# First raw Bass version of the two-sided feature network: ring-buffered float32r split matmul with looped engines, clip, and three small dense layers

A Trainium2 kernel in raw Bass, reviewed for correctness before it was run.

## The reference

~~~python
import numpy as np
import jax
import jax.numpy as jnp
def _softmax(x, axis=-1):
    return jax.nn.softmax(x, axis=axis)
def _gelu(x):
    return jax.nn.gelu(x, approximate=True)
def _silu(x):
    return jax.nn.silu(x)
def _sigmoid(x):
    return jax.nn.sigmoid(x)
def _layernorm(x, axis=-1, eps=1e-05):
    m = jnp.mean(x, axis=axis, keepdims=True)
    v = jnp.var(x, axis=axis, keepdims=True)
    return (x - m) / jnp.sqrt(v + eps)
def _scatter_add(tgt, idx, src, axis=0):
    return tgt.at[idx].add(src)
def _segment_sum(src, seg, n):
    return jax.ops.segment_sum(src, seg, n)
kernel_name = 'mk_rec_standalone_d1_rec_r8_4dcdac'
def setup_inputs(seed: int=0):
    np.random.seed(seed)
    _w = jnp.asarray
    def _rec_inputs():
        import jax
        import jax.numpy as jnp
        _rk = jax.random.key(seed)
        r_white_features = jax.random.uniform(jax.random.fold_in(_rk, 1), (512, 5120), jnp.float32, 0.0, 1)
        r_black_features = jax.random.uniform(jax.random.fold_in(_rk, 2), (512, 5120), jnp.float32, 0.0, 1)
        r_side_to_move = jnp.ones((512,), jnp.float32)
        return (r_white_features, r_black_features, r_side_to_move)
    r_white_features, r_black_features, r_side_to_move = _rec_inputs()
    def _L0_rec_setup():
        import jax, jax.numpy as jnp
        import numpy as np
        B = 512
        IN = 5120
        H = 256
        key = jax.random.key(seed)
        ks = jax.random.split(key, 10)
        white_features = jax.random.uniform(ks[0], (B, IN), dtype=jnp.float32)
        black_features = jax.random.uniform(ks[1], (B, IN), dtype=jnp.float32)
        side_to_move = jnp.ones((B,), dtype=jnp.float32)
        W_ft = 0.1 * jax.random.normal(ks[2], (H, IN), dtype=jnp.float32)
        def xavier(k, shape):
            fan_out, fan_in = shape
            std = float(np.sqrt(2.0 / (fan_in + fan_out)))
            return std * jax.random.normal(k, shape, dtype=jnp.float32)
        W1 = xavier(ks[3], (32, 2 * H))
        b1 = jnp.zeros((32,), jnp.float32)
        W2 = xavier(ks[4], (32, 32))
        b2 = jnp.zeros((32,), jnp.float32)
        W3 = xavier(ks[5], (1, 32))
        b3 = jnp.zeros((1,), jnp.float32)
        return {'white_features': white_features, 'black_features': black_features, 'side_to_move': side_to_move, 'W_ft': W_ft, 'W1': W1, 'b1': b1, 'W2': W2, 'b2': b2, 'W3': W3, 'b3': b3}
    _L0_rec_all = _L0_rec_setup()
    _L0_rec_in = {k: v for k, v in _L0_rec_all.items() if k in ('W_ft', 'W1', 'b1', 'W2', 'b2', 'W3', 'b3')}
    del _L0_rec_all
    return {'r_white_features': r_white_features, 'r_black_features': r_black_features, 'r_side_to_move': r_side_to_move, 'L0_rec_W_ft': _L0_rec_in['W_ft'], 'L0_rec_W1': _L0_rec_in['W1'], 'L0_rec_b1': _L0_rec_in['b1'], 'L0_rec_W2': _L0_rec_in['W2'], 'L0_rec_b2': _L0_rec_in['b2'], 'L0_rec_W3': _L0_rec_in['W3'], 'L0_rec_b3': _L0_rec_in['b3']}
def reference(r_white_features, r_black_features, r_side_to_move, L0_rec_W_ft, L0_rec_W1, L0_rec_b1, L0_rec_W2, L0_rec_b2, L0_rec_W3, L0_rec_b3):
    import jax
    import jax.numpy as jnp
    def _L0_rec_ref(white_features, black_features, side_to_move, W_ft, W1, b1, W2, b2, W3, b3):
        import jax, jax.numpy as jnp
        import numpy as np
        B = 512
        IN = 5120
        H = 256
        wh = jnp.clip(white_features @ W_ft.T, 0.0, 1.0)
        bh = jnp.clip(black_features @ W_ft.T, 0.0, 1.0)
        x = jnp.concatenate([wh, bh], axis=1)
        x = jax.nn.relu(x @ W1.T + b1)
        x = jax.nn.relu(x @ W2.T + b2)
        evaluation = x @ W3.T + b3
        return evaluation * side_to_move[:, None]
    y = _L0_rec_ref(r_white_features, r_black_features, r_side_to_move, L0_rec_W_ft, L0_rec_W1, L0_rec_b1, L0_rec_W2, L0_rec_b2, L0_rec_W3, L0_rec_b3)
    return y
_drawn_inputs = setup_inputs
def setup_inputs(seed=0):
    import zlib
    import numpy as np
    out = dict(_drawn_inputs(seed))
    spreads = {'r_side_to_move': (1.0, 0.2), 'L0_rec_b1': (0.0, 0.1), 'L0_rec_b2': (0.0, 0.1)}
    factors = {}
    for name, (base, spread) in spreads.items():
        noise = np.random.default_rng([zlib.crc32(name.encode()), seed]).standard_normal(out[name].shape)
        drawn = base * np.exp(spread * noise) if base else spread * noise
        out[name] = jnp.asarray(drawn.astype(out[name].dtype))
    for name, factor in factors.items():
        out[name] = (out[name] * factor).astype(out[name].dtype)
    return out
~~~

## The kernel

A first version; none has passed the check yet.

The kernel multiplies both sides' features by one shared weight matrix. It streams 40 contraction tiles through an eight-slot ring in which each row packs the weights and both feature sets. ScalarE rounds each tile to a float32r high part and VectorE forms the float32r remainder, so three fast products (high·high, high·low, low·high) recover nearly fp32 accuracy. Zero matmuls open the four accumulators, so the looped products never need a start flag. The last four tiles are ordered by accumulator, so that clipping and the first dense layer overlap the remaining products.

~~~python
import concourse.bass as bass
from concourse import mybir
from contextlib import ExitStack
P = 128
BATCH = 512
IN = 5120
H = 256
L = 32
SIDES = 2
KT = IN // P
HB = H // P
ROW = H + SIDES * BATCH
RING = 8
TURNS = KT // RING
GROUPED = 4
HALF = BATCH // 2
def feature_net_kernel(
    nc: bass.Bass,
    packed: bass.AP,
    side_to_move: bass.AP,
    w1t: bass.AP,
    b1: bass.AP,
    w2t: bass.AP,
    b2: bass.AP,
    w3t: bass.AP,
    b3: bass.AP,
    out: bass.AP,
):
    f32 = mybir.dt.float32
    f32r = mybir.dt.float32r
    ALU = mybir.AluOpType
    ACT = mybir.ActivationFunctionType
    assert KT % RING == 0 and GROUPED <= RING
    packed_v = packed.rearrange("(p t) n -> p t n", t=KT)
    ctx = ExitStack()
    with ctx:
        def sb(name, shape, dt=f32):
            return ctx.enter_context(nc.sbuf_tensor(name, shape, dt))
        def bank(name):
            return ctx.enter_context(nc.psum_tensor(name, [P, BATCH], f32))
        def sem(name):
            return ctx.enter_context(nc.semaphore(name))
        raw = sb("raw", [P, RING, ROW])
        high = sb("high", [P, RING, ROW], f32r)
        low = sb("low", [P, RING, ROW], f32r)
        zeros = sb("zeros", [P, BATCH], f32)
        zeros_r = sb("zeros_r", [P, BATCH], f32r)
        clipped = sb("clipped", [P, SIDES * HB, BATCH])
        w1_sb = sb("w1_sb", [P, SIDES * HB, L])
        w2_sb = sb("w2_sb", [L, L])
        w3_sb = sb("w3_sb", [L, 1])
        b1_sb = sb("b1_sb", [L, 1])
        b2_sb = sb("b2_sb", [L, 1])
        b3_sb = sb("b3_sb", [1, 1])
        stm_sb = sb("stm_sb", [1, BATCH])
        l1_sb = sb("l1_sb", [L, BATCH])
        l2_sb = sb("l2_sb", [L, BATCH])
        out_sb = sb("out_sb", [1, BATCH])
        acc = [bank(f"acc{g}") for g in range(SIDES * HB)]
        l1_ps = [bank(f"l1_ps{c}") for c in range(2)]
        l2_ps = [bank(f"l2_ps{c}") for c in range(2)]
        l3_ps = [acc[0], acc[1]]
        raw_loaded = [sem(f"raw_loaded{s}") for s in range(RING)]
        high_ready = sem("high_ready")
        low_ready = sem("low_ready")
        tile_used = sem("tile_used")
        params_loaded = sem("params_loaded")
        zeros_set = sem("zeros_set")
        zeros_ready = sem("zeros_ready")
        group_done = sem("group_done")
        clip_done = sem("clip_done")
        l1_done = sem("l1_done")
        l1_relu = sem("l1_relu")
        l2_done = sem("l2_done")
        l2_relu = sem("l2_relu")
        l3_done = sem("l3_done")
        row_done = sem("row_done")
        out_stored = sem("out_stored")
        block = ctx.enter_context(nc.Block())
        def half(c):
            return slice(c * HALF, (c + 1) * HALF)
        @block.sync
        def _(sync):
            for s in range(RING):
                sync.dma_start(raw[:, s, :], packed_v[:, s, :]).then_inc(raw_loaded[s], 16)
            params = [(w1_sb[:, :, :], w1t.rearrange("(g p) j -> p g j", p=P)), (w2_sb[:, :], w2t),
                      (w3_sb[:, :], w3t), (b1_sb[:, :], b1), (b2_sb[:, :], b2), (b3_sb[:, :], b3),
                      (stm_sb[:, :], side_to_move)]
            for dst, src in params:
                sync.dma_start(dst, src).then_inc(params_loaded, 16)
            with sync.Fori(1, TURNS) as turn:
                for s in range(RING):
                    sync.wait_ge(low_ready, (turn - 1) * RING + s + 1)
                    sync.dma_start(raw[:, s, :],
                                   packed_v[:, bass.ds(turn * RING + s, 1), :].rearrange("p t n -> p (t n)")
                                   ).then_inc(raw_loaded[s], 16)
            sync.wait_ge(row_done, 2)
            sync.dma_start(out, out_sb[:, :]).then_inc(out_stored, 16)
            sync.wait_ge(out_stored, 16)
        @block.gpsimd
        def _(gpsimd):
            nc.gpsimd.memset(zeros[:, :], 0.0).then_inc(zeros_set, 1)
        @block.scalar
        def _(act):
            act.wait_ge(zeros_set, 1)
            nc.scalar.activation(zeros_r[:, :], zeros[:, :], ACT.Copy).then_inc(zeros_ready, 1)
            for s in range(RING):
                act.wait_ge(raw_loaded[s], 16)
                nc.scalar.activation(high[:, s, :], raw[:, s, :], ACT.Copy).then_inc(high_ready, 1)
            with act.Fori(1, TURNS) as turn:
                for s in range(RING):
                    act.wait_ge(raw_loaded[s], 16 * (turn + 1))
                    act.wait_ge(tile_used, (turn - 1) * RING + s + 1)
                    nc.scalar.activation(high[:, s, :], raw[:, s, :], ACT.Copy).then_inc(high_ready, 1)
            act.wait_ge(params_loaded, 16 * 7)
            for c in range(2):
                act.wait_ge(l1_done, c + 1)
                nc.scalar.activation(l1_sb[:, half(c)], l1_ps[c][0:L, 0:HALF], ACT.Relu,
                                     bias=b1_sb[:, :]).then_inc(l1_relu, 1)
        @block.vector
        def _(dve):
            def split_low(s):
                nc.vector.tensor_tensor(low[:, s, :], raw[:, s, :], high[:, s, :].bitcast(f32),
                                        ALU.subtract).then_inc(low_ready, 1)
            for s in range(RING):
                dve.wait_ge(high_ready, s + 1)
                split_low(s)
            with dve.Fori(1, TURNS) as turn:
                for s in range(RING):
                    dve.wait_ge(high_ready, turn * RING + s + 1)
                    split_low(s)
            dve.wait_ge(params_loaded, 16 * 7)
            for g in range(SIDES * HB):
                dve.wait_ge(group_done, g + 1)
                for c in range(2):
                    nc.vector.tensor_scalar(clipped[:, g, half(c)], acc[g][:, half(c)], 0.0, 1.0,
                                            ALU.max, ALU.min).then_inc(clip_done, 1)
            for c in range(2):
                dve.wait_ge(l2_done, c + 1)
                nc.vector.tensor_scalar(l2_sb[:, half(c)], l2_ps[c][0:L, 0:HALF], b2_sb[:, :], 0.0,
                                        ALU.add, ALU.max).then_inc(l2_relu, 1)
            for c in range(2):
                dve.wait_ge(l3_done, c + 1)
                nc.vector.scalar_tensor_tensor(out=out_sb[:, half(c)], in0=l3_ps[c][0:1, 0:HALF],
                                               scalar=b3_sb[:, :], in1=stm_sb[:, half(c)],
                                               op0=ALU.add, op1=ALU.mult).then_inc(row_done, 1)
        @block.tensor
        def _(pe):
            pe.wait_ge(zeros_ready, 1)
            for g in range(SIDES * HB):
                nc.tensor.matmul(acc[g][:, :], zeros_r[:, 0:P], zeros_r[:, :], start=True, stop=False)
            def product(s, g, w, x, stop=False):
                side, hb = g // HB, g % HB
                return nc.tensor.matmul(acc[g][:, :], w[:, s, hb * P:(hb + 1) * P],
                                        x[:, s, H + side * BATCH:H + (side + 1) * BATCH],
                                        start=False, stop=stop)
            def tile(s):
                for hb in range(HB):
                    for x in (high, low):
                        for side in range(SIDES):
                            product(s, side * HB + hb, high, x)
                    for side in range(SIDES):
                        last = product(s, side * HB + hb, low, high)
                last.then_inc(tile_used, 1)
            with pe.Fori(0, TURNS - 1) as turn:
                for s in range(RING):
                    pe.wait_ge(low_ready, turn * RING + s + 1)
                    tile(s)
            for s in range(RING - GROUPED):
                pe.wait_ge(low_ready, KT - RING + s + 1)
                tile(s)
            pe.wait_ge(low_ready, KT)
            def layer1(g, c):
                return nc.tensor.matmul(l1_ps[c][0:L, 0:HALF], w1_sb[:, g, :], clipped[:, g, half(c)],
                                        start=(g == 0), stop=(g == SIDES * HB - 1))
            for g in range(SIDES * HB):
                for s in range(RING - GROUPED, RING):
                    product(s, g, high, high)
                    product(s, g, high, low)
                    last = product(s, g, low, high, stop=(s == RING - 1))
                last.then_inc(group_done, 1)
                if g >= 1:
                    pe.wait_ge(clip_done, 2 * g)
                    for c in range(2):
                        layer1(g - 1, c)
            for c in range(2):
                pe.wait_ge(clip_done, 2 * (SIDES * HB - 1) + c + 1)
                layer1(SIDES * HB - 1, c).then_inc(l1_done, 1)
            for c in range(2):
                pe.wait_ge(l1_relu, c + 1)
                nc.tensor.matmul(l2_ps[c][0:L, 0:HALF], w2_sb[:, :], l1_sb[:, half(c)],
                                 start=True, stop=True).then_inc(l2_done, 1)
            for c in range(2):
                pe.wait_ge(l2_relu, c + 1)
                nc.tensor.matmul(l3_ps[c][0:1, 0:HALF], w3_sb[:, :], l2_sb[:, half(c)],
                                 start=True, stop=True).then_inc(l3_done, 1)
def kernel(r_white_features, r_black_features, r_side_to_move, L0_rec_W_ft, L0_rec_W1, L0_rec_b1,
           L0_rec_W2, L0_rec_b2, L0_rec_W3, L0_rec_b3):
    import numpy as np
    import concourse.bacc as bacc
    from concourse.bass_utils import run_bass_kernel_spmd
    packed = np.concatenate([np.asarray(L0_rec_W_ft).T, np.asarray(r_white_features).T,
                             np.asarray(r_black_features).T], axis=1)
    laid = {
        "packed": packed,
        "side_to_move": np.asarray(r_side_to_move).reshape(1, BATCH),
        "w1t": np.asarray(L0_rec_W1).T,
        "b1": np.asarray(L0_rec_b1).reshape(L, 1),
        "w2t": np.asarray(L0_rec_W2).T,
        "b2": np.asarray(L0_rec_b2).reshape(L, 1),
        "w3t": np.asarray(L0_rec_W3).T,
        "b3": np.asarray(L0_rec_b3).reshape(1, 1),
    }
    nc = bacc.Bacc("TRN2", target_bir_lowering=False, num_devices=1)
    arrays, args = {}, []
    for name, a in laid.items():
        arrays[name] = np.ascontiguousarray(a)
        args.append(nc.dram_tensor(name, a.shape, mybir.dt.from_np(a.dtype), kind="ExternalInput").ap())
    out = nc.dram_tensor("out", (1, BATCH), mybir.dt.float32, kind="ExternalOutput").ap()
    feature_net_kernel(nc, *args, out)
    r = run_bass_kernel_spmd(nc, [arrays], core_ids=[0])
    return r.results[0]["out"].reshape(BATCH, 1)
~~~

## The check

The check is the build for the chip, then a run in the instruction-level simulator with its race detector on. The run must end, and the outputs must be finite and agree with the reference within bounds. The ways it can end:

A. it passes
B. a data race: two accesses to the same memory (SBUF, PSUM or DRAM) that nothing orders, a PSUM bank conflict among them
C. a semaphore race: a wait that different increments can meet, or an increment or clear that is not ordered with a wait and can change what the wait sees
D. deadlock or hang: instructions wait on each other for ever, whether the build finds the cycle, the simulator stops, or the run times out
E. NaN or inf turns up in an output or on the way
F. wrong values: finite, but they differ from the reference by more than the check allows
G. a read of memory that was never written or still holds another tile's data, or an access out of bounds
H. the build refuses the kernel: no space, an operand or instruction that the hardware rules do not allow, or a check of the builder such as low-precision accumulation
I. the chip stops the program with an error

## The review, before the run

**Raw ring.** Sync refills `raw[:, s, :]` after `sync.wait_ge(low_ready, (turn - 1) * RING + s + 1)`. That count means VectorE has finished the slot's subtract. The subtract itself waited on `high_ready`, so ScalarE's read is finished too. Each slot has its own `raw_loaded[s]` with one DMA in flight, and it reaches 16·(turn+1), up to 80. ScalarE waits for exactly that value.

**High and low rings.** ScalarE overwrites `high[s]` after `tile_used >= (turn - 1) * RING + s + 1`. The increment sits on the tile's last matmul, and the Trainium skill's page "TensorE: Matmul & The Clock Gate" says matmuls complete in program order, so it covers all twelve. VectorE's earlier read of `high[s]` is ordered through `low_ready`, the refill and `raw_loaded`. VectorE does not wait on `tile_used` before rewriting `low[s]`. Its wait `high_ready >= turn * RING + s + 1` can only be met by the ScalarE copy that did wait, so the order holds transitively.

**Counts.**
- `high_ready` and `low_ready` each rise by 8 + 4·8 = 40, and the largest wait is 40.
- `tile_used` rises by 32 in the PE loop and 4 after it, and ScalarE's largest wait is 3·8 + 8 = 32.
- The PE loop covers tiles 0–31, the tail covers slots 0–3 of the last turn, and the grouped part covers slots 4–7 after `low_ready >= 40`.
- `params_loaded` has seven DMAs and is waited at 112, so no partial mix satisfies it.
- `group_done` reaches 4, `clip_done` reaches 8, and each half-layer semaphore reaches 2.

**Deadlock.** PE waits for `clip_done >= 2*g` only after signalling group g. VectorE needs `group_done >= g` for those clips, and PE has already given it. ScalarE's last refill wait needs 32 tiles, which PE finishes without needing any later slot.

**PSUM.** Four accumulators, two `l1_ps` and two `l2_ps` tiles fill exactly eight 2 KiB banks. While VectorE clips `acc[g]`, PE writes `acc[g+1]` or `l1_ps`. The halves of layers 1, 2 and 3 use separate banks, so evacuating half 0 does not meet the write of half 1. `l3_ps = [acc[0], acc[1]]` is reused after PE has waited for `clip_done` 8, so the old reads are finished. The zero matmul with `start=True` covers all 128 partitions and 512 columns, and later products accumulate onto set bits. `layer1` starts at g == 0 in its own banks, so no open group is cleared by another; this is the zero-region rule in the skill's "PSUM — Partial Sum Buffer".

**Parameters.** PE never waits on `params_loaded`. VectorE waits for it before the first clip, and PE reads `w1_sb`, `w2_sb` and `w3_sb` only after `clip_done`. ScalarE waits for it directly before reading `b1_sb`.

**Layout.** The `(p t)` split permutes K identically for weights and features. `g = side * HB + hb` matches the concatenation order and the `(g p) j` load of `w1t`. W2 and W3 arrive transposed as stationary operands. The last operation is (l3 + b3)·stm, with one PSUM input.

**Initialisation and space.** `zeros` is set by GpSimd before ScalarE reads it. Every element of `high`, `low`, `clipped`, `l1_sb`, `l2_sb` and `out_sb` is written before it is read. SBUF use is about 144 KB per partition.

**Numerics.** Only low·low is dropped. Even if float32r rounding behaved more coarsely than planned, the clip to [0, 1] limits the effect on the output. The dense layers run in fp32.

**Least trusted place.** This is the float32r path: ScalarE and VectorE outputs typed f32r, and the read `high[:, s, :].bitcast(f32)`. Beside it stand the register-valued waits and `bass.ds` slices inside per-engine `Fori`. Each matmul operand is written in f32r by a compute instruction, the zeros included, and both operands of each product share the dtype. No operand rule seen here is broken, so the remaining risk is a builder refusal.

Chances: A 0.77, B 0.04, C 0.03, D 0.03, E 0.01, F 0.03, G 0.01, H 0.07, I 0.01.

Forecast: A.

## The result

The version passed the check.

## Why

The run passed. No other run is shown, so the slips below are worked out from the code and were not run.

**The low ring.** VectorE rewrites `low[:, s, :]` without waiting for `tile_used`. What orders it is a chain. ScalarE runs `act.wait_ge(tile_used, (turn - 1) * RING + s + 1)` before it copies into `high[:, s, :]` and raises `high_ready`. VectorE then runs `dve.wait_ge(high_ready, turn * RING + s + 1)`.

With tiles counted from 0, the rewrite of slot 0 for tile 8 needs `high_ready` 9. ScalarE raises it to 9 only after `tile_used` 1, which sits on the last of tile 0's twelve matmuls. Without that one ScalarE wait, both `high` and `low` would be rewritten with nothing to order them against PE's reads. With `turn` in place of `turn - 1`, ScalarE would wait for tile 8 itself, which PE cannot finish before that same copy, and the kernel would hang.

**The raw ring.** The refill waits for `low_ready`, so VectorE has finished with the slot. VectorE had waited for `high_ready`, so ScalarE has finished too. Each slot has its own `raw_loaded[s]`, with one transfer in flight on it. One semaphore for all eight slots would let a later transfer's increments fill an earlier one's count.

**The end of the stream.** Only 36 tiles raise `tile_used`: 32 in the PE loop and 4 after it. This is enough, because the largest wait is 3·8 + 8 = 32 and the grouped tiles' slots are not refilled after those tiles. `low_ready` ends at 40, which is what `pe.wait_ge(low_ready, KT)` asks for.

**Accumulators.** A looped body has one fixed start flag, so all its products use `start=False`. The zero matmuls with `start=True, stop=False` write all 128 partitions and 512 columns of each accumulator first. Without them the sums would rest on whatever data and written-bits the banks held before. With `start=True` inside the body, each such product would discard the partial sum.

**Banks.** Four accumulators, two `l1_ps` and two `l2_ps` make eight full banks. VectorE clips `acc[g]` while PE writes another accumulator or an `l1_ps` bank. Each column half of a small layer has its own bank, so draining one half does not meet the writing of the other. `l3_ps = [acc[0], acc[1]]` is safe because PE has by then waited for `clip_done` 8, so all clip reads are over. A pair of halves in one bank would have put a VectorE or ScalarE read beside a PE write.

**Parameters.** PE reads `w1_sb` with no wait of its own on the loads. VectorE's `dve.wait_ge(params_loaded, 16 * 7)` stands before the first clip, and PE reads `w1_sb` only after `clip_done`. If that wait moved below the clip loop, `clip_done` would no longer carry it to PE before layer 1.

**Numerics.** `low` is the raw value minus the rounded `high`, itself written as float32r, and both products of `low` with `high` are kept. Of the four products only low·low is dropped. The values met the check's bounds, but the margin is not shown. It is not shown either whether `high * high` alone would have passed.

## On a chip

The pass leaves open whether the chip's float32r rounding and products give the same accuracy as the simulator's; nothing shown settles that. The bank separation and the opening `start=True` matmuls follow the rules of the Trainium skill's page "PSUM — Partial Sum Buffer", but no chip run is shown.

## The review in hindsight

The forecast was right. The deciding step was following `low[s]` through a wait that VectorE does not have: "Its wait `high_ready >= turn * RING + s + 1` can only be met by the ScalarE copy that did wait, so the order holds transitively." The same method covered `params_loaded` for PE, and the count of 36 `tile_used` increments against a largest wait of 32 closed the end of the stream.

One argument was weak: "Even if float32r rounding behaved more coarsely than planned, the clip to [0, 1] limits the effect on the output." Clipping hides an error only where the value stays outside the band. With weights of spread 0.1 and 5120 uniform features, the pre-activation spread is about 0.1·sqrt(5120/3) ≈ 4.1, so roughly a tenth of the values lie between 0 and 1 and pass their error on unchanged. The sound support is the three-product split, which the review gave in the sentence before.

The residual doubt about a builder refusal of the f32r operands and the `bitcast(f32)` read was fair, since nothing shown states those operand rules. The pass closes it for this build.

## What to carry to other kernels

When an engine rewrites a ring slot with no wait of its own on the reader, name the semaphore increment it does wait for and check that its producer waited for the reader, with real counts for the first reuse. Compare the final count of each semaphore with the largest wait on it, especially where a peeled tail stops incrementing. When an accumulation runs inside a machine loop, find the matmul that opens each bank before the loop and check that it covers every partition and column used later. Keep a bank that one engine drains apart from the bank PE is writing.
